# A change to a kernel

A Trainium2 kernel in raw Bass for eight cores. Each change is traced through the code before it is run; then its result is given, and at the end why.

## The inputs

From the reference program:

~~~python
kernel_name = 'mk_decoder_postln_d2_seqx_r8_d0ede3'
~~~

The reference program's inputs, by name, type and shape, before any split over the cores:

~~~text
x: float32 [16, 64, 512]
ctx_4096: float32 [16, 64, 512]
L0_attn_weight_qkv: float32 [6144, 512]
L0_attn_weight_proj: float32 [512, 4096]
L0_xattn_Wq: float32 [512, 512]
L0_xattn_bq: float32 [512]
L0_xattn_Wk: float32 [512, 512]
L0_xattn_bk: float32 [512]
L0_xattn_Wv: float32 [512, 512]
L0_xattn_bv: float32 [512]
L0_xattn_interference: float32 [16, 4, 4]
L0_xattn_amp: float32 [1]
L0_xattn_Wo: float32 [512, 512]
L0_xattn_bo: float32 [512]
L0_ffn_W_base: float32 [512, 512]
L0_ffn_b_base: float32 [512]
L0_ffn_W_router: float32 [8, 512]
L0_ffn_b_router: float32 [8]
L0_ffn_lora_A: float32 [8, 512, 16]
L0_ffn_lora_B: float32 [8, 16, 512]
L1_attn_Wq: float32 [4096, 512]
L1_attn_Wk: float32 [1024, 512]
L1_attn_Wv: float32 [1024, 512]
L1_attn_Wo: float32 [512, 4096]
L1_xattn_Wq: float32 [512, 512]
L1_xattn_bq: float32 [512]
L1_xattn_Wk: float32 [512, 128]
L1_xattn_bk: float32 [128]
L1_xattn_Wv: float32 [512, 128]
L1_xattn_bv: float32 [128]
L1_xattn_Wo: float32 [512, 512]
L1_xattn_bo: float32 [512]
L1_ffn_router_w: float32 [512, 16]
L1_ffn_router_b: float32 [16]
L1_ffn_router_bias: float32 [16]
L1_ffn_ew1: float32 [16, 512, 128]
L1_ffn_eb1: float32 [16, 128]
L1_ffn_ew2: float32 [16, 512, 128]
L1_ffn_eb2: float32 [16, 128]
L1_ffn_ew3: float32 [16, 128, 512]
L1_ffn_eb3: float32 [16, 512]
L1_ffn_sw1: float32 [512, 256]
L1_ffn_sb1: float32 [256]
L1_ffn_sw2: float32 [512, 256]
L1_ffn_sb2: float32 [256]
L1_ffn_sw3: float32 [256, 512]
L1_ffn_sb3: float32 [512]
~~~

## The kernel

This version passes the check below. Parts that the changes do not touch are left out, as marked.

~~~python
from contextlib import ExitStack
import numpy as np
import concourse.bass as bass
from concourse import mybir
F32 = mybir.dt.float32
F32R = mybir.dt.float32r
ALU = mybir.AluOpType
ACT = mybir.ActivationFunctionType
AX = mybir.AxisListType
CORES = 8
P = 128
SEQ_A, SEQ_B, DM = 16, 64, 512
BATCHES = SEQ_A // CORES
KC = DM // P
GROUPS, QPG, HD = 8, 4, 128
HEADS = GROUPS * QPG
SB = SEQ_B
KEYS = SEQ_A * SEQ_B
PAIR_KEYS = 2 * SEQ_A
PAIRS = SEQ_B // 2
QUARTERS = 4
QUARTER_PAIRS = PAIRS // QUARTERS
JS = PAIRS // 4
EPS = 1e-5
MASKED = -1e30
BLOCK = 1024
# ... lines 27 to 30 left out
def wait(engine, semaphore, value):
    if value > 0:
        engine.wait_ge(semaphore, value)
def three_pass(pe, out, s_hi, s_lo, m_hi, m_lo, start, stop):
    pe.matmul(out, s_hi, m_hi, start=start, stop=False, skip_group_check=True)
    pe.matmul(out, s_hi, m_lo, start=False, stop=False, skip_group_check=True)
    return pe.matmul(out, s_lo, m_hi, start=False, stop=stop, skip_group_check=True)
# ... lines 38 to 41 left out
class WeightStream:
    def __init__(self, nc, ctx, flat):
        self.nc, self.flat = nc, flat
        self.raw = ctx.enter_context(nc.sbuf_tensor("w_raw", [P, RAW_SLOTS, BLOCK], F32))
        self.w_hi = ctx.enter_context(nc.sbuf_tensor("w_hi", [P, SPLIT_SLOTS, BLOCK], F32R))
        self.w_lo = ctx.enter_context(nc.sbuf_tensor("w_lo", [P, SPLIT_SLOTS, BLOCK], F32R))
# ... lines 48 to 52 left out
    def block(self, width, used_by, split=False):
        n = len(self.widths)
        self.widths.append(width)
        self.used_by.append(used_by)
        self.offset.append(self.offset[-1] + P * width)
        if split:
            self.split_at[n] = len(self.split)
            self.split.append(n)
        return n
# ... lines 62 to 72 left out
    def high(self, act, n):
# ... lines 74 to 77 left out
        self.nc.scalar.copy(self.w_hi[:, m % SPLIT_SLOTS, 0:w], self.raw[:, n % RAW_SLOTS, 0:w]).then_inc(self.hi_done, 1)
# ... lines 79 to 91 left out
    def columns(self, n, start, stop):
        return self.raw[:, n % RAW_SLOTS, start:stop]
class Core:
    def __init__(self, nc, ctx, d):
        self.nc, self.d = nc, d
        sb = lambda name, shape, dt=F32: ctx.enter_context(nc.sbuf_tensor(name, shape, dt))
        self.stream = WeightStream(nc, ctx, d["weights"])
# ... lines 99 to 102 left out
        self.bank = ctx.enter_context(nc.psum_tensor("banks", [P, 8, 512], F32))
        self.sem = lambda name: nc.alloc_semaphore(name=name)
        self.norm_semaphores = [self.sem("norm_" + name) for name in Norm.NAMES]
        self.cross_semaphores = [self.sem("cross_" + name) for name in CrossAttention.NAMES]
        self.still = sb("still", [P, P])
        self.still_set = self.sem("still_set")
        self.eps = sb("eps", [P, 1])
        self.eps_set = self.sem("eps_set")
        self.ident_loaded = self.sem("ident_loaded")
        self.ctx_loaded = self.sem("ctx_loaded")
    def project(self, pe, out, blocks, n, start=True, stop=True, source=None, chunks=range(KC)):
        x = self.xT if source is None else source
        per_block = KC // len(blocks)
        for k in chunks:
            if k % per_block == 0:
                self.stream.ready(pe, blocks[k // per_block])
            col = k % per_block * n
            mm = pe.matmul(out, x[:, k, :], self.stream.columns(blocks[k // per_block], col, col + n),
                           start=start and k == 0, stop=stop and k == KC - 1, skip_group_check=True)
        return mm
    def busy(self, pe, b, n):
        for _ in range(n):
            pe.matmul(self.bank[:, b, 0:P], self.still[:], self.still[:], start=True, stop=True, skip_group_check=True)
    def residual(self, pe, out, start):
        return pe.matmul(out, self.ident[:], self.x[:], start=start, stop=False, skip_group_check=True)
class Norm:
    CHAIN = 6
    HALF = DM // 2
    NAMES = ("step", "dev_done", "normed", "turned", "x_front_done", "x_back_done")
    def __init__(self, core, ctx, name, i, out_bank, turn_banks, out_done):
        self.core, self.nc, self.i = core, core.nc, i
        sb = lambda n, shape: ctx.enter_context(core.nc.sbuf_tensor(f"{name}_{n}", shape, F32))
# ... lines 135 to 140 left out
    def rows(self, dve):
# ... lines 142 to 157 left out
        for h in range(2):
            half = slice(h * self.HALF, (h + 1) * self.HALF)
            nc.vector.tensor_scalar(x[:, half], self.out[:, half], self.mv[:, 0:1], self.rstd[:, 0:1],
                                    ALU.subtract, ALU.mult).then_inc(self.normed, 1)
    def root(self, act, after=None):
# ... lines 163 to 168 left out
    def turn(self, pe):
        for h in range(2):
            pe.wait_ge(self.normed, 2 * self.i + h + 1)
            for k in range(KC // 2):
                col = h * self.HALF + k * P
                mm = pe.transpose(self.turn_banks[h][:, k * P:(k + 1) * P], self.core.x[:, col:col + P], self.core.ident[:])
            mm.then_inc(self.turned, 1)
    def front(self, act):
        act.wait_ge(self.turned, 2 * self.i + 1)
        self.nc.scalar.copy(self.halves(self.core.xT, 0), self.turn_banks[0]).then_inc(self.x_front_done, 1)
# ... lines 179 to 184 left out
class Constants:
    def __init__(self, core, ctx, name, widths, rows={}):
        self.d = {n: core.d[f"{name}_{n}"] for n in widths}
        self.rows = rows
        self.tensors = {n: ctx.enter_context(core.nc.sbuf_tensor(f"{name}_{n}", [rows.get(n, P), w], F32)) for n, w in widths.items()}
        self.semaphore = core.sem(f"{name}_small_loaded")
        self.loaded = (self.semaphore, 16 * len(widths))
    def load(self, sp):
        for n, to in self.tensors.items():
            src = self.d[n]
            if n not in self.rows and src.shape[0] == 1:
                src = src.broadcast_to([P, src.shape[1]])
            sp.dma_start(to[:], src).then_inc(self.semaphore, 16)
    def __getitem__(self, n):
        return self.tensors[n]
class ColumnAttention:
    def __init__(self, core, ctx):
        self.core, self.nc = core, core.nc
        sb = lambda name, shape, dt=F32, where=ctx: where.enter_context(core.nc.sbuf_tensor(f"l0a_{name}", shape, dt))
        sem = lambda name: core.sem(f"l0a_{name}")
        self.mask = sb("mask", [P, P])
        self.sT = sb("sT", [P, 2, 2, P])
# ... lines 207 to 213 stand in the diff
        self.xkT = sb("xkT", [P, KC, KEYS])
# ... lines 215 to 227 stand in the diff
            if g == 0:
                self.wq[g] = [block(DM, (self.q_done, 1)) for _ in range(KC)]
                continue
            first = block(BLOCK, (self.q_done, g + 1))
# ... lines 232 to 238 stand in the diff
                self.wv.append(block(BLOCK, (self.o_done, g + 2)))
            if g > 0:
                self.wo[g - 1] = [block(BLOCK, (self.out_done, 2 * g - 1 + h), split=True) for h in range(2)]
        self.wo[GROUPS - 1] = [block(BLOCK, (self.out_done, 2 * GROUPS - 1 + h), split=True) for h in range(2)]
        self.last = (self.out_done, 2 * GROUPS)
    def sync(self, sp):
        core, d = self.core, self.core.d
        sp.dma_start(core.xT[:].rearrange("p k n -> p (k n)"), d["xqT"]).then_inc(self.xq_loaded, 16)
        core.stream.load(sp, self.wq[5][1] + 1)
        for k in range(KC):
            sp.dma_start(self.xkT[:, k, :], d["xkT"][:, k * KEYS:(k + 1) * KEYS]).then_inc(self.keys_loaded, 16)
        sp.dma_start(core.ident[:], d["ident"]).then_inc(core.ident_loaded, 16)
        sp.dma_start(self.mask[:], d["mask0"]).then_inc(self.mask_loaded, 16)
        core.stream.load(sp, self.wq[GROUPS - 1][1] + 1)
        sp.dma_start(core.x[:], d["x_rows"]).then_inc(self.x_loaded, 16)
# ... lines 254 to 259 stand in the diff
            wait(pe, self.qT_lo_done, g - 1)
            per_block = KC // len(self.wq[g])
            for k in range(KC):
                n = self.wq[g][k // per_block]
                if k % per_block == 0:
                    stream.ready(pe, n)
                for h in range(QPG):
                    col = k % per_block * DM + h * HD
                    mm = pe.matmul(bank[:, g % 2, h * P:(h + 1) * P], stream.columns(n, col, col + HD), core.xT[:, k, :],
                                   start=k == 0 and h == 0, stop=k == KC - 1, skip_group_check=True)
            mm.then_inc(self.q_done, 1)
        def absorb(g):
            pe.wait_ge(self.qT_lo_done, g + 1)
            stream.ready(pe, self.wk[g // 2])
            for c in range(KC):
                wait(pe, (self.qk_even_done, self.qk_odd_done)[c % 2], 2 * (g - 1) + c // 2 + 1)
                col = g % 2 * DM + c * P
                w_hi, w_lo = stream.halves(self.wk[g // 2], col, col + P)
# ... lines 278 to 286 stand in the diff
                                   start=c == 0, stop=c == KC - 1, skip_group_check=True, tile_position=(0, i * PAIR_KEYS))
            if j == 1:
                mm.then_inc(self.scores_done, 1)
        def turn_scores(q):
            if q == 0:
                pe.wait_ge(core.ident_loaded, 16)
            pe.wait_ge(self.masked, q + 1)
            wait(pe, self.shifted, q - 1)
            for j in range(2):
                mm = pe.transpose(bank[:, 2 + q % 2, j * P:(j + 1) * P], self.sT[:, q % 2, j, :], core.ident[:])
            mm.then_inc(self.scores_turned, 1)
        def turn_probs(q):
            pe.wait_ge(self.prob_ready, q + 1)
            for j in range(2):
                mm = pe.transpose(bank[:, self.prob_bank(q), j * P:(j + 1) * P],
# ... lines 302 to 329 stand in the diff
                               start=n == 0, stop=n == KC - 1, skip_group_check=True)
            mm.then_inc(self.o_done, 1)
        def output(g):
            pe.wait_ge(self.o_lo_done, g + 1)
            for h in range(QPG):
                if h % 2 == 0:
# ... lines 336 to 351 left out
        pe.wait_ge(self.qk_odd_done, 2 * GROUPS)
        scores(0, 0)
        scores(0, 1)
        for q in range(1, QUARTERS):
            scores(q, 0)
            turn_scores(q - 1)
# ... lines 358 to 384 stand in the diff
    def absorbed_keys(self, g, c):
        to = self.qk[:, c, :, QPG * g:QPG * (g + 1)]
        return to, self.core.bank[:, 4 + c, :].rearrange("p (h t) -> p t h", h=QPG)
    def next_outputs(self, g):
        blocks = [n for pair in self.wo.values() for n in pair]
        return blocks[2:3] if g == 0 else blocks[2 * g + 1:2 * g + 3]
    def scalar(self, act):
        nc, bank, stream = self.nc, self.core.bank, self.core.stream
        def read_absorbed(g):
            for c in (1, 3):
                act.wait_ge(self.absorbed, KC * g + c + 1)
                nc.scalar.copy(*self.absorbed_keys(g, c)).then_inc(self.qk_odd_done, 1)
        for g in range(GROUPS):
            act.wait_ge(self.q_done, g + 1)
            wait(act, self.absorbed, KC * (g - 1))
            nc.scalar.copy(self.qT_hi[:, g % 2], bank[:, g % 2, :]).then_inc(self.qT_hi_done, 1)
            if g % 2 == 0:
                stream.high(act, self.wk[g // 2])
            if g > 0:
                read_absorbed(g - 1)
        read_absorbed(GROUPS - 1)
        def exponent(q):
            act.wait_ge(self.shifted, q + 1)
# ... lines 408 to 429 stand in the diff
        for g in range(GROUPS):
            act.wait_ge(self.o_done, g + 1)
            wait(act, self.out_done, 2 * (g - 1))
            nc.scalar.copy(*self.by_row(self.oT_hi, g)).then_inc(self.o_hi_done, 1)
            for n in self.next_outputs(g):
                stream.high(act, n)
    def vector_queries(self, dve):
        nc, bank, stream = self.nc, self.core.bank, self.core.stream
# ... lines 438 to 451 left out
    def vector_softmax(self, dve):
        nc, bank = self.nc, self.core.bank
        def mask_scores(q):
            dve.wait_ge(self.scores_done, q + 1)
            wait(dve, self.scores_turned, q - 1)
            nc.vector.tensor_tensor(self.sT[:, q % 2], bank[:, q % 2, 0:2 * P].rearrange("p (j n) -> p j n", j=2),
                                    bcast(self.mask[:], 1, 2), ALU.add).then_inc(self.masked, 1)
        def shift(q):
            scores = bank[:, 2 + q % 2, 0:2 * P].rearrange("p (a b) -> p a b", b=PAIR_KEYS)
            dve.wait_ge(self.scores_turned, q + 1)
            nc.vector.tensor_reduce(self.top[:, q], scores, AX.X, ALU.max).then_inc(self.top_done, 1)
            dve.wait_ge(self.top_done, q + 1)
            nc.vector.tensor_tensor(self.prob[:, q], scores, bcast(self.top[:, q], 2, PAIR_KEYS), ALU.subtract).then_inc(self.shifted, 1)
        def row_totals(q):
            dve.wait_ge(self.exp_done, q + 1)
# ... lines 467 to 503 stand in the diff
        for n in self.wo[0]:
            stream.low(dve, n)
        for g in range(GROUPS):
            dve.wait_ge(self.o_hi_done, g + 1)
            to, src = self.by_row(self.oT_lo, g)
            nc.vector.tensor_tensor(to, src, self.by_row(self.oT_hi, g)[0].bitcast(F32), ALU.subtract).then_inc(self.o_lo_done, 1)
            for n in self.next_outputs(g):
                stream.low(dve, n)
# ... lines 512 to 518 stand in the diff
class CrossAttention:
    NAMES = ("mix_step", "k_done", "v_done", "q_done", "v_read", "kT_done", "vT_done", "qT_done", "k_mixed", "v_mixed", "q_mixed", "k_ready",
             "q_ready", "zeroed", "v_masked", "scores_done", "top_done", "shifted", "exp_done", "total_done",
             "inv_done", "prob_ready", "prob_turned", "probT_ready", "av_done", "o_done", "out_done",
             "x_biased")
    def __init__(self, core, ctx, name, mixed, before, small, mix=None):
        self.core, self.nc, self.mixed, self.before, self.small, self.mix = core, core.nc, mixed, before, small, mix
# ... lines 526 to 531 left out
        sb = lambda n, shape, dt=F32: ctx.enter_context(core.nc.sbuf_tensor(f"{name}_{n}", shape, dt))
# ... lines 533 to 539 left out
        self.probT = sb("probT", [P, 2, 4, P])
# ... lines 541 to 548 left out
        (self.mix_step, self.k_done, self.v_done, self.q_done, self.v_read, self.kT_done, self.vT_done, self.qT_done, self.k_mixed, self.v_mixed,
         self.q_mixed, self.k_ready, self.q_ready, self.zeroed, self.v_masked, self.scores_done, self.top_done, self.shifted,
         self.exp_done, self.total_done, self.inv_done, self.prob_ready, self.prob_turned, self.probT_ready, self.av_done,
         self.o_done, self.out_done, self.x_biased) = core.cross_semaphores
        self.once, self.past, self.norm = (1, 0, 0) if mixed else (2, DM // 32 // 2, 3)
        block = core.stream.block
        self.wk = [block(BLOCK, (self.k_done, self.once)) for _ in range(2)]
        self.wv = [block(BLOCK, (self.v_done, self.once)) for _ in range(2)] if mixed else [block(KC * P, (self.v_done, self.once))]
        self.wq = [block(BLOCK, (self.q_done, self.once)) for _ in range(2)]
        self.wo = [block(BLOCK, (self.out_done, self.once)) for _ in range(2)]
        self.last = (self.out_done, self.once)
    def unit(self, w, i):
        return w // 2, slice(w // 2 * self.unit_rows, (w // 2 + 1) * self.unit_rows), 2 * (w % 2) + i
    def project_turned(self, pe, b, blocks, source, chunks=range(KC)):
        for k in chunks:
            if k % 2 == 0:
                self.core.stream.ready(pe, blocks[k // 2])
            for f in range(KC):
                col = k % 2 * DM + f * P
                mm = pe.matmul(self.core.bank[:, b, f * P:(f + 1) * P], self.core.stream.columns(blocks[k // 2], col, col + P),
                               source[:, k, :], start=k == 0 and f == 0, stop=k == KC - 1, skip_group_check=True)
        return mm
    def project_keys(self, pe):
        core = self.core
# ... lines 573 to 575 left out
        core, bank = self.core, self.core.bank
# ... lines 577 to 582 left out
    def mix_keys(self, pe):
        bank = self.core.bank
        pe.wait_ge(self.mix_step, 1 + 2 * KC)
        pe.wait_ge(self.kT_done, self.once)
        for c in range(KC):
            mm = pe.matmul(bank[:, 0, c * P:(c + 1) * P], self.mix[:, c, :], self.KT[:, c, :], start=True, stop=True, skip_group_check=True)
        mm.then_inc(self.k_mixed, 1)
    def mix_values(self, pe):
        bank = self.core.bank
        pe.wait_ge(self.vT_done, self.once)
        for c in range(KC):
            mm = pe.matmul(bank[:, 6, c * P:(c + 1) * P], self.VT[:, c, :], self.mix[:, c, :], start=True, stop=True, skip_group_check=True)
        mm.then_inc(self.v_mixed, 1)
    def tensor(self, pe):
        core, bank = self.core, self.core.bank
        queries = self.Qmix if self.mixed else self.QT
        pP, pO = bank[:, 4, :], bank[:, 6, :].rearrange("p (c n) -> p c n", c=KC)
        def scores(w):
            wait(pe, self.shifted, self.past + w - 3)
            for i in range(2):
                _, r, c = self.unit(w, i)
                for b in range(2):
                    mm = pe.matmul(bank[b * SB:(b + 1) * SB, w % 4, i * 4 * SB:(i + 1) * 4 * SB],
                                   queries[r, c, b * SB:(b + 1) * SB], self.Kmask[r, c, :, b * SB:(b + 1) * SB],
                                   start=True, stop=True, skip_group_check=True, tile_position=(r.start, b * SB))
            mm.then_inc(self.scores_done, 1)
        def turn_probs(w):
            pe.wait_ge(self.prob_ready, self.past + w + 1)
            wait(pe, self.probT_ready, self.past + w)
            for i in range(4):
                mm = pe.transpose(pP[:, i * P:(i + 1) * P], self.prob[:, w % 4, 2 * i:2 * i + 2, :].rearrange("p a b -> p (a b)"), core.ident[:])
            mm.then_inc(self.prob_turned, 1)
        def attend(w):
# ... lines 616 to 618 left out
            for i in range(2):
                _, r, c = self.unit(w, i)
                for b in range(2):
                    for pair in range(2):
                        col = pair * DM + c * P
                        mm = pe.matmul(pO[r, c, b * SB:(b + 1) * SB], self.Vmask[:, b, col + r.start:col + r.stop],
                                       self.probT[:, w % 2, 2 * i + pair, b * SB:(b + 1) * SB],
                                       start=pair == 0, stop=pair == 1, skip_group_check=True, tile_position=(0, r.start))
            mm.then_inc(self.av_done, 1)
        self.project_turned(pe, 2, self.wq, core.xT).then_inc(self.q_done, 1)
        if self.mixed:
# ... lines 630 to 632 left out
            for c in range(KC):
                mm = pe.matmul(bank[:, 7, c * P:(c + 1) * P], self.mix[:, c, :], self.QT[:, c, :], start=True, stop=True, skip_group_check=True)
# ... lines 635 to 655 left out
        nc, bank, stream = self.nc, self.core.bank, self.core.stream
# ... lines 657 to 666 left out
    def scalar_values(self, act):
        nc = self.nc
        act.wait_ge(self.zeroed, self.once)
        act.wait_ge(*((self.v_mixed, 1) if self.mixed else (self.v_read, 1)))
        for b in range(2):
            for m2 in range(2):
                ins = nc.scalar.copy(*self.masked_v(b, m2))
        ins.then_inc(self.v_masked, 1)
    def masked_v(self, b, m2):
        D, width = self.D, DM + 2 * self.D
        rows = self.Vmask[m2 * SB:(m2 + 1) * SB, b, D * m2:D * m2 + 2 * width]
        to = rows.rearrange("p (pair q) -> p pair q", pair=2)[:, :, 0:DM].rearrange("p pair (k r) -> p pair k r", r=4 * D)
        if self.mixed:
            v = self.core.bank[b * SB:(b + 1) * SB, 6, :]
            src = v.rearrange("p (k pair m d) -> p pair k m d", pair=2, m=2, d=D)[:, :, :, m2]
# ... lines 682 to 684 left out
        return to[:, :, :, 0:D], src
    def scalar(self, act):
        nc, core, bank, stream = self.nc, self.core, self.core.bank, self.core.stream
# ... lines 688 to 690 left out
        def read_probT(w):
            act.wait_ge(self.prob_turned, self.past + w + 1)
            wait(act, self.av_done, self.past + w - 1)
            nc.scalar.copy(self.probT[:, w % 2].rearrange("p i n -> p (i n)"), bank[:, 4, :]).then_inc(self.probT_ready, 1)
        def exponent(w):
            act.wait_ge(self.shifted, self.past + w + 1)
            nc.scalar.activation(self.prob[:, w % 4], self.prob[:, w % 4], ACT.Exp, scale=self.scale).then_inc(self.exp_done, 1)
        for w in range(3):
            exponent(w)
        for w in range(self.W):
            read_probT(w)
            if w + 3 < self.W:
                exponent(w + 3)
        act.wait_ge(self.av_done, self.past + self.W)
        nc.scalar.copy(self.oT[:].rearrange("p c n -> p (c n)"), bank[:, 6, :]).then_inc(self.o_done, 1)
    def vector_context(self, dve):
        nc, bank = self.nc, self.core.bank
# ... lines 708 to 716 left out
        nc, core = self.nc, self.core
# ... lines 718 to 726 left out
    def add_bias(self, to, b, i):
        return self.nc.vector.tensor_tensor(to[:], self.core.bank[:, b, :].rearrange("p (c n) -> p c n", c=KC),
                                            bcast(self.biases[:, i], 2, P), ALU.add)
    def vector(self, dve):
        nc, core, bank = self.nc, self.core, self.core.bank
# ... lines 732 to 736 left out
        def soften(ahead, behind):
# ... lines 738 to 741 left out
            if behind is not None:
                dve.wait_ge(self.exp_done, self.past + behind + 1)
                nc.vector.tensor_reduce(self.total[:, behind % 4], self.prob[:, behind % 4], AX.X, ALU.add).then_inc(self.total_done, 1)
            if behind is not None:
                dve.wait_ge(self.total_done, self.past + behind + 1)
                wait(dve, self.prob_ready, self.past + behind - 3)
                nc.vector.reciprocal(self.inv[:, behind % 4], self.total[:, behind % 4]).then_inc(self.inv_done, 1)
            if ahead is not None:
                dve.wait_ge(self.top_done, self.past + ahead + 1)
                wait(dve, self.prob_turned, self.past + ahead - 3)
                nc.vector.tensor_tensor(self.prob[:, ahead % 4], scores, bcast(self.top[:, ahead % 4], 2, SB),
                                        ALU.subtract).then_inc(self.shifted, 1)
        for w in range(self.W + 1):
            soften(w if w < self.W else None, w - 1 if w > 0 else None)
    def gpsimd(self, pool, norm_before):
        nc, core, stream = self.nc, self.core, self.core.stream
        pool.wait_ge(*self.before)
        nc.gpsimd.memset(self.Vmask[:], 0.0).then_inc(self.zeroed, 1)
# ... lines 760 to 762 left out
        for w in range(self.W):
            pool.wait_ge(self.inv_done, self.past + w + 1)
            nc.gpsimd.tensor_tensor(self.prob[:, w % 4], self.prob[:, w % 4], bcast(self.inv[:, w % 4], 2, SB),
                                    ALU.mult).then_inc(self.prob_ready, 1)
class LowRankExperts:
    def __init__(self, core, ctx, name, before, small):
        self.core, self.nc, self.before, self.small = core, core.nc, before, small
        sb = lambda n, shape, dt=F32: ctx.enter_context(core.nc.sbuf_tensor(f"{name}_{n}", shape, dt))
        sem = lambda n: core.sem(f"{name}_{n}")
# ... lines 772 to 776 left out
        (self.x_biased, self.low_rank_done, self.step, self.hw_done, self.hw_turned, self.hwT_done,
         self.base_done, self.out_done) = map(sem, names)
        block = core.stream.block
        self.w_low = [block(BLOCK, (self.low_rank_done, 1))]
        self.w_base = [block(BLOCK, (self.base_done, 1)) for _ in range(2)]
        self.w_up = block(DM, (self.out_done, 1))
        self.last = (self.out_done, 1)
    def tensor(self, pe):
        core, bank, stream = self.core, self.core.bank, self.core.stream
# ... lines 786 to 793 left out
        pe.matmul(bank[:, 7, :], self.hwT[:], stream.columns(self.w_up, 0, DM), start=False, stop=True,
                  skip_group_check=True).then_inc(self.out_done, 1)
    def scalar(self, act):
        nc, bank = self.nc, self.core.bank
        act.wait_ge(self.hw_turned, 1)
        nc.scalar.copy(self.hwT[:], bank[:, 1, 0:P]).then_inc(self.hwT_done, 1)
    def vector(self, dve):
        nc, bank = self.nc, self.core.bank
# ... lines 802 to 818 left out
        nc, core = self.nc, self.core
# ... lines 820 to 822 left out
class RowAttention:
    NQK = (QPG + 1) * P
    def __init__(self, core, ctx, before, small):
        self.core, self.nc, self.before, self.small = core, core.nc, before, small
        sb = lambda name, shape, dt=F32: ctx.enter_context(core.nc.sbuf_tensor(f"l1a_{name}", shape, dt))
        sem = lambda name: core.sem(f"l1a_{name}")
# ... lines 829 to 834 left out
        self.probT = sb("probT", [P, 2, 2, P])
        self.oT_hi, self.oT_lo = [sb(n, [P, 2, QPG, P], F32R) for n in ("oT_hi", "oT_lo")]
        names = ("mask_rounded", "wq_used", "proj_done", "rope_read", "rope_done", "v_done", "scores_done", "top_done", "shifted", "exp_done",
                 "total_done", "inv_done", "prob_ready", "prob_turned", "probT_done", "av_done", "o_hi_done", "o_lo_done", "out_done")
        (self.mask_rounded, self.wq_used, self.proj_done, self.rope_read, self.rope_done, self.v_done, self.scores_done, self.top_done, self.shifted,
         self.exp_done, self.total_done, self.inv_done, self.prob_ready, self.prob_turned, self.probT_done, self.av_done,
         self.o_hi_done, self.o_lo_done, self.out_done) = map(sem, names)
        block = core.stream.block
        self.wq, self.wkv, self.wo = {}, {}, {}
        for g in range(GROUPS + 2):
            if g < GROUPS:
                self.wq[g] = [block(BLOCK, (self.wq_used, 2 * g + h + 1)) for h in range(2)]
                self.wkv[g] = block(BLOCK, (self.proj_done, g + 1))
            if g >= 2:
                self.wo[g - 2] = [block(BLOCK, (self.out_done, 2 * (g - 2) + h + 1), split=True) for h in range(2)]
# ... lines 850 to 853 left out
    def tensor(self, pe, cross):
        core, bank, stream = self.core, self.core.bank, self.core.stream
        def project(g):
            to, n = self.projected(g), self.NQK
            before = {1: 0, 2: 1}.get(g, g)
            wait(pe, self.rope_read, before)
            wait(pe, self.v_done, before)
            for k in range(KC):
                if k % 2 == 0:
                    stream.ready(pe, self.wq[g][k // 2])
                for h in range(QPG):
                    col = k % 2 * DM + h * HD
                    mm = pe.matmul(to[:, h * P:(h + 1) * P], stream.columns(self.wq[g][k // 2], col, col + HD), core.xT[:, k, :],
                                   start=k == 0 and h == 0, stop=k == KC - 1, skip_group_check=True)
# ... lines 868 to 870 left out
            for k in range(KC):
                col = k * 2 * HD
                pe.matmul(to[:, n - P:n], stream.columns(self.wkv[g], col, col + HD), core.xT[:, k, :],
                          start=k == 0, stop=k == KC - 1, skip_group_check=True)
                mm = pe.matmul(to[:, n:n + HD], core.xT[:, k, :], stream.columns(self.wkv[g], col + HD, col + 2 * HD),
                               start=False, stop=k == KC - 1, skip_group_check=True)
            mm.then_inc(self.proj_done, 1)
        def scores(g):
            pe.wait_ge(self.rope_done, g + 1)
            wait(pe, self.shifted, g)
# ... lines 881 to 889 left out
        def turn_probs(g):
            pe.wait_ge(self.prob_ready, g + 1)
            wait(pe, self.probT_done, g)
# ... lines 893 to 895 left out
            mm.then_inc(self.prob_turned, 1)
        def attend(g):
            pe.wait_ge(self.probT_done, g + 1)
            pe.wait_ge(self.v_done, max(g + 1, 2))
            wait(pe, self.o_lo_done, g)
            for b in range(2):
                for odd in range(2):
                    rows = slice(odd * SB, (odd + 1) * SB)
                    to = bank[:, 2 + odd, 0:2 * P].rearrange("p (j b n) -> p j b n", j=2, b=2)[:, :, b, :]
# ... lines 905 to 941 left out
    def scalar(self, act, cross):
        nc, bank, stream = self.nc, self.core.bank, self.core.stream
        def read_v(g):
            act.wait_ge(self.rope_read, g + 1)
            wait(act, self.av_done, 2 * (g - 2))
# ... lines 947 to 949 left out
            nc.scalar.copy(self.v[SB:P, g % 3, 1, :], v[0:SB]).then_inc(self.v_done, 1)
        def read_attended(g):
            act.wait_ge(self.av_done, 2 * (g + 1))
            wait(act, self.out_done, 2 * (g - 1))
            nc.scalar.copy(*self.attended(self.oT_hi, g)).then_inc(self.o_hi_done, 1)
        act.wait_ge(*self.small.loaded)
        nc.scalar.copy(self.mask_r[:], self.small["mask"][:])
        nc.scalar.copy(self.ident_r[:], self.core.ident[:]).then_inc(self.mask_rounded, 1)
        read_v(0)
        read_v(1)
        for g in range(GROUPS):
            if g > 0:
                read_attended(g - 1)
            act.wait_ge(self.shifted, g + 1)
# ... lines 964 to 966 left out
            act.wait_ge(self.prob_turned, g + 1)
            wait(act, self.av_done, 2 * (g - 1))
            nc.scalar.copy(self.probT[:, g % 2].rearrange("p j n -> p (j n)"), bank[:, 5, 0:2 * P]).then_inc(self.probT_done, 1)
# ... lines 970 to 974 left out
    def vector(self, dve, cross):
        nc, bank, stream = self.nc, self.core.bank, self.core.stream
        mid, times = HD // 2, 2 * (QPG + 1)
        def rope(g):
            dve.wait_ge(self.proj_done, g + 1)
            wait(dve, self.rope_done, g - 1)
# ... lines 981 to 985 left out
        def low_attended(g):
            dve.wait_ge(self.o_hi_done, g + 1)
            to, src = self.attended(self.oT_lo, g)
            nc.vector.tensor_tensor(to, src, self.attended(self.oT_hi, g)[0].bitcast(F32), ALU.subtract).then_inc(self.o_lo_done, 1)
# ... lines 990 to 992 left out
        for g in range(GROUPS):
# ... lines 994 to 999 left out
            wait(dve, self.prob_turned, g - 1)
            nc.vector.tensor_tensor(self.prob[:, g % 2], scores, bcast(self.top[:, g % 2], 2, SB), ALU.subtract).then_inc(self.shifted, 1)
            dve.wait_ge(self.exp_done, g + 1)
            nc.vector.tensor_reduce(self.total[:, g % 2], self.prob[:, g % 2], AX.X, ALU.add).then_inc(self.total_done, 1)
            dve.wait_ge(self.total_done, g + 1)
            wait(dve, self.prob_ready, g - 1)
            nc.vector.reciprocal(self.inv[:, g % 2], self.total[:, g % 2]).then_inc(self.inv_done, 1)
# ... lines 1007 to 1011 left out
    def gpsimd(self, pool):
        nc = self.nc
        def rope_add(g):
            pool.wait_ge(self.rope_read, g + 1)
            wait(pool, self.scores_done, g - 1)
# ... lines 1017 to 1019 left out
        for g in range(GROUPS):
            pool.wait_ge(self.inv_done, g + 1)
            nc.gpsimd.tensor_tensor(self.prob[:, g % 2], self.prob[:, g % 2], bcast(self.inv[:, g % 2], 2, SB),
                                    ALU.mult).then_inc(self.prob_ready, 1)
            if g + 2 < GROUPS:
                rope_add(g + 2)
class RoutedExperts:
    STEPS = 1 + E1 // QUAD
    def __init__(self, core, ctx, name, before, small):
        self.core, self.nc, self.before, self.small = core, core.nc, before, small
        sb = lambda n, shape, dt=F32: ctx.enter_context(core.nc.sbuf_tensor(f"{name}_{n}", shape, dt))
        sem = lambda n: core.sem(f"{name}_{n}")
# ... lines 1032 to 1041 left out
        (self.x_biased, self.r_done, self.step, self.exp_done, self.gate_turned, self.gateT_read, self.h_done,
         self.a1_done, self.a2_done, self.silu_done, self.hid_done, self.h_turned, self.hT_done, self.y_done) = map(sem, names)
        block = core.stream.block
# ... lines 1045 to 1053 left out
    def columns(self, s):
        return (slice(0, 2 * P), 2 * P) if s == 0 else (slice(2 * P + (s - 1) * DM, 2 * P + s * DM), DM)
    def tensor(self, pe):
        core, bank, stream = self.core, self.core.bank, self.core.stream
        def hidden(s):
            wait(pe, self.a1_done, s - 1)
            wait(pe, self.a2_done, s - 1)
# ... lines 1061 to 1065 left out
        def turn_hidden(s):
            pe.wait_ge(self.hid_done, s + 1)
            wait(pe, self.hT_done, s - 1)
# ... lines 1069 to 1099 left out
    def scalar(self, act):
        nc, bank = self.nc, self.core.bank
        act.wait_ge(self.step, 3)
        nc.scalar.activation(self.score[:], self.score[:], ACT.Exp).then_inc(self.exp_done, 1)
        for s in range(self.STEPS):
# ... lines 1105 to 1108 left out
            wait(act, self.y_done, s - 1)
            nc.scalar.copy(self.hT[:, s % 2, 0:n], bank[:, 4 + s % 2, 0:n]).then_inc(self.hT_done, 1)
            if s == 1:
                act.wait_ge(self.gate_turned, 1)
                nc.scalar.copy(self.gateT[:], bank[0:E1, 6, P:2 * P]).then_inc(self.gateT_read, 1)
    def vector(self, dve):
        nc, bank = self.nc, self.core.bank
# ... lines 1116 to 1128 left out
        def biased(s):
            col, n = self.columns(s)
            h1, h2 = (bank[:, 0, 0:n], bank[:, 0, n:2 * n]) if s == 0 else (bank[:, s % 2, :], bank[:, 2 + s % 2, :])
            dve.wait_ge(self.h_done, 2 * s + 2)
            wait(dve, self.hid_done, s - 1)
            nc.vector.tensor_tensor(self.a1[:, s % 2, 0:n], h1, self.b1[:, col], ALU.add).then_inc(self.a1_done, 1)
            nc.vector.tensor_tensor(self.a2[:, s % 2, 0:n], h2, self.b2[:, col], ALU.add).then_inc(self.a2_done, 1)
        def product(s):
            dve.wait_ge(self.silu_done, s + 1)
            dve.wait_ge(self.a2_done, s + 1)
            wait(dve, self.h_turned, s - 1)
# ... lines 1140 to 1176 left out
        nc, core = self.nc, self.core
# ... lines 1178 to 1180 left out
def build(nc, d, out):
    with ExitStack() as ctx:
        core = Core(nc, ctx, d)
# ... lines 1184 to 1209 left out
        stored = core.sem("stored")
        stream = core.stream
# ... lines 1212 to 1403 left out
def _lay_out(inputs):
# ... lines 1405 to 1409 left out
    for layer in range(2):
        o, to = f"L{layer}_xattn_", f"x{layer}_"
# ... lines 1412 to 1435 left out
def kernel(**inputs):
# ... lines 1437 to 1445 left out
    rows = [res["out_0_dram"].reshape(BATCHES, SEQ_B, DM) for res in r.results]
    return np.concatenate(rows, axis=0)
~~~

## The check

Each version is built for the chip and then run in the instruction-level simulator with its race detector on. The run must end, and the outputs must be finite and agree with the reference within bounds. A version can fail by a data race, a semaphore race, a deadlock, NaN or inf, wrong values, a read of memory that it has not written, or a refusal by the build. The simulator fills memory that was never written with NaN and refuses most reads of bytes that still belong to an earlier tile.

## Change 1, to the kernel above

~~~diff
--- before.py
+++ after.py
@@ -207,7 +207,7 @@
         self.prob = sb("prob", [P, QUARTERS, QUARTER_PAIRS, PAIR_KEYS])
         self.top, self.total, self.inv = [sb(n, [P, QUARTERS, QUARTER_PAIRS]) for n in ("top", "total", "inv")]
         self.oT_hi, self.oT_lo = [sb(n, [P, 2, QPG, P], F32R) for n in ("oT_hi", "oT_lo")]
-        self.pbd = sb("pbd", [P, JS, 2, P])
+        self.probT = sb("probT", [P, JS, P])
         with ExitStack() as early:
             self.qk = sb("qk", [P, KC, P, HEADS], F32, early)
         self.u = sb("u", [P, KC, HEADS, P])
@@ -215,13 +215,13 @@
         self.qT_hi, self.qT_lo = [sb(n, [P, 2, QPG * P], F32R) for n in ("qT_hi", "qT_lo")]
         names = ("xq_loaded", "mask_loaded", "keys_loaded", "x_loaded", "q_done", "qT_hi_done", "qT_lo_done", "absorbed",
                  "qk_even_done", "qk_odd_done", "scores_done", "masked", "scores_turned", "top_done", "shifted", "exp_done",
-                 "total_done", "inv_done", "prob_ready", "zeroed", "prob_turned", "pbd_front_done", "pbd_back_done",
+                 "total_done", "inv_done", "prob_ready", "prob_turned", "probT_done",
                  "u_front_done", "u_back_done", "o_done", "o_hi_done", "o_lo_done", "out_done")
         (self.xq_loaded, self.mask_loaded, self.keys_loaded, self.x_loaded, self.q_done, self.qT_hi_done, self.qT_lo_done, self.absorbed,
          self.qk_even_done, self.qk_odd_done, self.scores_done, self.masked, self.scores_turned, self.top_done, self.shifted, self.exp_done,
-         self.total_done, self.inv_done, self.prob_ready, self.zeroed, self.prob_turned, self.pbd_front_done, self.pbd_back_done,
+         self.total_done, self.inv_done, self.prob_ready, self.prob_turned, self.probT_done,
          self.u_front_done, self.u_back_done, self.o_done, self.o_hi_done, self.o_lo_done, self.out_done) = map(sem, names)
-        self.averaged = {b: sem(f"averaged{b}") for b in (4, 5, 6, 7)}
+        self.averaged = [sem(f"averaged{i}") for i in range(4)]
         block = core.stream.block
         self.wq, self.wk = {}, {}
         for g in range(GROUPS):
@@ -232,7 +232,7 @@
             if g % 2 == 1:
                 self.wk[g // 2] = block(BLOCK, (self.absorbed, KC * (g + 1)), split=True)
             self.wq[g] = [first, block(BLOCK, (self.q_done, g + 1))]
-        self.rows = [block(BLOCK, (self.averaged[5], 2 * (i + 1))) for i in range(JS // 2)]
+        self.rows = [block(BLOCK, (self.averaged[3], 2 * (i + 1))) for i in range(JS // 2)]
         self.wv, self.wo = [], {}
         for g in range(GROUPS):
             if g % 2 == 0:
@@ -254,6 +254,8 @@
         sp.dma_start(core.ctx_raw[:].rearrange("p k n -> p (k n)"), d["ctxT"]).then_inc(core.ctx_loaded, 16)
     def prob_bank(self, q):
         return (4, 5, 0, 1)[q]
+    def average_bank(self, j, i):
+        return i if j >= 2 and j % 2 == 0 else 4 + i
     def tensor(self, pe):
         core, bank, stream = self.core, self.core.bank, self.core.stream
         def query(g):
@@ -278,9 +280,9 @@
                 three_pass(pe, bank[:, 4 + c, :], w_hi, w_lo, self.qT_hi[:, g % 2], self.qT_lo[:, g % 2], True, True).then_inc(self.absorbed, 1)
         def scores(q, j):
             wait(pe, self.masked, q - 1)
-            for i in range(4):
-                pair = QUARTER_PAIRS * q + 4 * j + i
-                for c in range(KC):
+            for c in range(KC):
+                for i in range(4):
+                    pair = QUARTER_PAIRS * q + 4 * j + i
                     mm = pe.matmul(bank[i * PAIR_KEYS:(i + 1) * PAIR_KEYS, q % 2, j * P:(j + 1) * P],
                                    self.xkT[:, c, pair * PAIR_KEYS:(pair + 1) * PAIR_KEYS],
                                    self.qk[:, c, 4 * pair:4 * pair + 4, :].rearrange("p t h -> p (t h)"),
@@ -302,28 +304,31 @@
                                   self.prob[:, q, 4 * j:4 * j + 4, :].rearrange("p a b -> p (a b)"), core.ident[:])
             mm.then_inc(self.prob_turned, 1)
         def average(j):
+            pe.wait_ge(self.probT_done, j // 2 + 1 if j < 2 else max(j // 2 + 1, QUARTERS if j == 2 else 0))
             if j % 2 == 0:
-                pe.wait_ge(self.pbd_front_done, j // 2 + 1)
-                pe.wait_ge(self.pbd_back_done, j // 2 + 1)
                 stream.ready(pe, self.rows[j // 2])
-            for c in (2, 3, 0, 1):
-                for r in range(2):
-                    b, rows = 4 + 2 * (c // 2) + r, slice(64 * r, 64 * (r + 1))
-                    if c % 2 == 0:
-                        wait(pe, self.u_back_done if c == 2 else self.u_front_done, 2 * (j - 1) + r + 1)
-                    col = j % 2 * DM + c * P
-                    mm = pe.matmul(bank[:, b, c % 2 * 2 * P:(c % 2 + 1) * 2 * P], stream.columns(self.rows[j // 2], col, col + P)[rows],
-                                   self.pbd[rows, j].rearrange("p i n -> p (i n)"), start=True, stop=True,
-                                   skip_group_check=True, tile_position=(64 * r, 0))
-                    if c % 2 == 1:
-                        mm.then_inc(self.averaged[b], 1)
+            if j == 2:
+                pe.wait_ge(self.shifted, QUARTERS)
+            else:
+                read = 1 if j == 1 else j - 1
+                wait(pe, self.u_front_done, 2 * read if j > 0 else 0)
+                wait(pe, self.u_back_done, 2 * read if j > 0 else 0)
+            for c in range(KC):
+                for i in range(4):
+                    rows, col = slice(i * PAIR_KEYS, (i + 1) * PAIR_KEYS), j % 2 * DM + c * P
+                    mm = pe.matmul(bank[:, self.average_bank(j, i), c * P:(c + 1) * P],
+                                   stream.columns(self.rows[j // 2], col, col + P)[rows], self.probT[rows, j, :],
+                                   start=c == 0, stop=c == KC - 1, skip_group_check=True, tile_position=(i * PAIR_KEYS, 0))
+                    if c == KC - 1:
+                        mm.then_inc(self.averaged[i], 1)
         def values(g):
             wait(pe, self.o_lo_done, g - 1)
             if g % 2 == 0:
                 stream.ready(pe, self.wv[g // 2])
+            if g == 0:
+                pe.wait_ge(self.u_back_done, 2 * JS)
+                pe.wait_ge(self.u_front_done, 2 * JS)
             for n, k in enumerate((2, 3, 0, 1)):
-                if g == 0 and k % 2 == 0:
-                    pe.wait_ge(self.u_back_done if k == 2 else self.u_front_done, 2 * JS)
                 col = g % 2 * DM + k * P
                 mm = pe.matmul(bank[:, g % 2, :], stream.columns(self.wv[g // 2], col, col + P),
                                self.u[:, k, QPG * g:QPG * (g + 1), :].rearrange("p h n -> p (h n)"),
@@ -358,27 +363,25 @@
             if q >= 2:
                 turn_probs(q - 2)
             scores(q, 1)
+        turn_scores(3)
+        average(0)
         turn_probs(2)
-        average(0)
-        turn_scores(3)
-        for j in range(1, 4):
-            average(j)
         turn_probs(3)
-        for j in range(4, JS):
+        for j in range(1, JS):
             average(j)
         pe.wait_ge(self.x_loaded, 16)
+        pe.wait_ge(self.u_back_done, 2 * (JS - 1))
         core.residual(pe, bank[:, 2, :], True)
         values(0)
         for g in range(GROUPS):
             if g + 1 < GROUPS:
                 values(g + 1)
             output(g)
-    def diagonal(self, q, i):
-        r = slice(i * PAIR_KEYS, (i + 1) * PAIR_KEYS)
-        return self.pbd[r, 2 * q:2 * q + 2, i % 2, :], self.core.bank[r, self.prob_bank(q), 0:2 * P].rearrange("p (j n) -> p j n", j=2)
-    def averages(self, j, c, r):
-        to = self.u[:, c:c + 2, :, 16 * j + 8 * r:16 * j + 8 * (r + 1)]
-        return to, self.core.bank[:, 4 + 2 * (c // 2) + r, :].rearrange("p (c n h) -> p c h n", c=2, h=HEADS)
+    def turned_probs(self, q):
+        return self.probT[:, 2 * q:2 * q + 2, :], self.core.bank[:, self.prob_bank(q), 0:2 * P].rearrange("p (j n) -> p j n", j=2)
+    def averages(self, j, i):
+        to = self.u[:, :, :, 16 * j + 4 * i:16 * j + 4 * (i + 1)]
+        return to, self.core.bank[:, self.average_bank(j, i), :].rearrange("p (c n h) -> p c h n", c=KC, h=HEADS)
     def by_row(self, oT, g):
         to = oT[:, g % 2].rearrange("p h (s b) -> p h s b", s=BATCHES)
         return to, self.core.bank[:, g % 2, :].rearrange("p (h b s) -> p h s b", h=QPG, s=BATCHES)
@@ -408,22 +411,20 @@
             nc.scalar.activation(self.prob[:, q], self.prob[:, q], ACT.Exp, scale=float(HD) ** -0.5).then_inc(self.exp_done, 1)
         def read_probs(q):
             act.wait_ge(self.prob_turned, q + 1)
-            nc.scalar.copy(*self.diagonal(q, 0))
-            nc.scalar.copy(*self.diagonal(q, 1)).then_inc(self.pbd_front_done, 1)
+            nc.scalar.copy(*self.turned_probs(q)).then_inc(self.probT_done, 1)
         def read_averages(j):
-            for r in range(2):
-                act.wait_ge(self.averaged[4 + r], j + 1)
-                nc.scalar.copy(*self.averages(j, 0, r)).then_inc(self.u_front_done, 1)
-        act.wait_ge(self.zeroed, 1)
-        for q in range(3):
+            for i in (0, 1):
+                act.wait_ge(self.averaged[i], j + 1)
+                nc.scalar.copy(*self.averages(j, i)).then_inc(self.u_front_done, 1)
+        exponent(0)
+        for q in range(1, QUARTERS):
             exponent(q)
-            read_probs(q)
+            if q < 3:
+                read_probs(q - 1)
         read_averages(0)
-        exponent(3)
-        for j in range(1, 4):
-            read_averages(j)
+        read_probs(2)
         read_probs(3)
-        for j in range(4, JS):
+        for j in range(1, JS):
             read_averages(j)
         for n in self.wo[0]:
             stream.high(act, n)
@@ -467,37 +468,19 @@
             nc.vector.tensor_reduce(self.total[:, q], self.prob[:, q], AX.X, ALU.add).then_inc(self.total_done, 1)
             dve.wait_ge(self.total_done, q + 1)
             nc.vector.reciprocal(self.inv[:, q], self.total[:, q]).then_inc(self.inv_done, 1)
-        def read_probs(q):
-            dve.wait_ge(self.prob_turned, q + 1)
-            nc.vector.tensor_copy(*self.diagonal(q, 2))
-            nc.vector.tensor_copy(*self.diagonal(q, 3)).then_inc(self.pbd_back_done, 1)
         def read_averages(j):
-            for r in range(2):
-                dve.wait_ge(self.averaged[6 + r], j + 1)
-                nc.vector.tensor_copy(*self.averages(j, 2, r)).then_inc(self.u_back_done, 1)
+            for i in (2, 3):
+                dve.wait_ge(self.averaged[i], j + 1)
+                nc.vector.tensor_copy(*self.averages(j, i)).then_inc(self.u_back_done, 1)
         dve.wait_ge(self.mask_loaded, 16)
-        dve.wait_ge(self.zeroed, 1)
         mask_scores(0)
         shift(0)
-        row_totals(0)
-        mask_scores(1)
-        shift(1)
-        read_probs(0)
-        row_totals(1)
-        mask_scores(2)
-        shift(2)
-        read_probs(1)
-        row_totals(2)
-        mask_scores(3)
-        read_probs(2)
-        read_averages(0)
-        shift(3)
-        read_averages(1)
-        row_totals(3)
-        read_averages(2)
-        read_averages(3)
-        read_probs(3)
-        for j in range(4, JS):
+        for q in range(1, QUARTERS):
+            mask_scores(q)
+            row_totals(q - 1)
+            shift(q)
+        row_totals(QUARTERS - 1)
+        for j in range(JS):
             read_averages(j)
     def vector_values(self, dve):
         nc, stream = self.nc, self.core.stream
@@ -512,7 +495,6 @@
     def gpsimd(self, pool):
         nc = self.nc
         nc.gpsimd.memset(self.core.eps[:], EPS).then_inc(self.core.eps_set, 1)
-        nc.gpsimd.memset(self.pbd[:], 0.0).then_inc(self.zeroed, 1)
         for q in range(QUARTERS):
             pool.wait_ge(self.inv_done, q + 1)
             nc.gpsimd.tensor_tensor(self.prob[:, q], self.prob[:, q], bcast(self.inv[:, q], 2, PAIR_KEYS), ALU.mult).then_inc(self.prob_ready, 1)
~~~

### Trace

1. Hunks in order.
 - `pbd` [P,8,2,128] becomes `probT` [P,8,128]; `zeroed`, `pbd_front_done` and `pbd_back_done` give way to `probT_done`; `averaged` becomes a list of four.
 - `rows` blocks are released by `averaged[3]`.
 - `average_bank` puts `average(j)` in banks 0-3 for j = 2, 4, 6 and in banks 4-7 otherwise.
 - `scores` swaps its c and i loops.
 - `average` runs four 32-row tiles, one bank each, with new waits; `values(0)` takes both u waits first.
 - The PE tail order changes: `turn_scores(3)`, `average(0)`, `turn_probs(2)`, `turn_probs(3)`, then `average(1..7)`, with one wait before the residual.
 - `turned_probs` and `averages` are new views; the ACT and DVE orders change; the Pool memset of `pbd` goes.

2. Space and removed waits. `probT` takes 4 KiB per partition against 8 KiB, so space shrinks. `zeroed` was waited on by ACT and DVE, and both waits leave with the memset. The zeros served the block diagonal; `probT` is copied whole by `turned_probs(q)`, 2q:2q+2 for q = 0..3, which covers j = 0..7. No unwritten bytes are read.

3. `scores`, loops swapped. For c = 0, i = 0..3 each matmul starts a group in its own 32-partition quadrant of bank q%2. Does interleaving clear another group's bits? The Trainium skill's PSUM page puts the zero region at bank times quadrants written, so the four groups are independent. When j = 1 starts, the j = 0 group in that quadrant has ended. This closes.

4. `average` arithmetic and flags. Stationary is rows 32i..32i+32 of a weight column block, moving is `probT[rows, j, :]` [32,128], output is 128 partitions by 128 columns of bank `average_bank(j, i)`. Only c = 0 has `start`; c = 1..3 land on other columns whose bits that start cleared, so they overwrite. The four row tiles go to four different banks, as the PSUM page demands of row tiles. `averages` reads (c n h) with n = 4, h = 32 into u columns 16j+4i..+4; for j = 7, i = 3 that ends at 128. Values agree with the old layout by pair.

5. Banks before `average(0)`. PE order by hand:
 - scores(0,0), scores(0,1)
 - scores(1,0), turn_scores(0), scores(1,1)
 - scores(2,0), turn_scores(1), turn_probs(0) into bank 4, scores(2,1)
 - scores(3,0), turn_scores(2), turn_probs(1) into bank 5, scores(3,1)
 - turn_scores(3), then `average(0)` into banks 4, 5, 6, 7.

 `prob_bank` returns `(4, 5, 0, 1)[q]`, so banks 4 and 5 hold turned probabilities that ACT must copy out first. Is each copy known to be finished?

6. Bank 4. `average(0)` waits `probT_done` at `j // 2 + 1` = 1, which is `read_probs(0)`. Closed for bank 4.

7. Bank 5. Its reader is `read_probs(1)` on ACT, `nc.scalar.copy(*self.turned_probs(q)).then_inc(self.probT_done, 1)`, raising the count to 2. `average(0)` asks only for 1. The u waits have value 0 at j = 0, which `wait` skips. What remains is an indirect order, so the waits PE has met by then are listed.
 - `turn_probs(1)`: `prob_ready` 2, from `inv_done` 2, from `row_totals(1)`, from `exp_done` 2, which is `exponent(1)`.
 - `turn_scores(3)`: `masked` 4 and `shifted` 2.
 - `stream.ready(pe, self.rows[0])`: lines left out, but by its name and use it concerns the block's load; this load's slot release comes from earlier PE work.

8. Can `masked` 4 carry ACT past `read_probs(1)`? ACT order is exponent(0), exponent(1), read_probs(0), exponent(2), read_probs(1), exponent(3), read_averages(0), read_probs(2), read_probs(3). DVE order is mask 0, shift 0, mask 1, row_totals 0, shift 1, mask 2, row_totals 1, shift 2, mask 3, row_totals 2, shift 3, row_totals 3. Before `mask_scores(3)` the latest ACT event DVE has waited on is `exp_done` 2. Both `exponent(2)` and `read_probs(1)` are later on ACT. The first signal from ACT after `read_probs(1)` is `exp_done` 4, reaching PE only through `prob_ready` 4 at `turn_probs(3)`, after `average(0)`.

9. So the i = 1 matmul of `average(0)`, c = 0, writes bank 5 columns 0:128 of all partitions, while `read_probs(1)` reads bank 5 columns 0:256 with nothing ordering them. In the old order `turn_probs(2)` stood before `average(0)`; its `prob_ready` 3 needed `exp_done` 3, which ACT then raised after `read_probs(1)`. Both the swap on PE and the moved `read_probs` on ACT removed that chain. By the PSUM page, a TensorE write with a ScalarE read of one bank and quadrant is also a collision.

10. Remaining banks. `turn_probs(2)` overwrites bank 0, whose mask read is within `masked` 4; `turn_probs(3)` overwrites bank 1 likewise. `average(1)` waits for 2 on both u counts, which frees banks 4-7. `average(2)` takes banks 0-3 behind `probT_done` 4 and `shifted` 4, covering banks 2 and 3 as read by `shift`. `average(3)` waits for 4 (j = 1 read), `average(4)` for 6 (j = 2 read), `average(7)` for 12 (j = 5 read, the last use of banks 4-7). The residual in bank 2 waits `u_back_done` 14, which includes j = 6, i = 2. `values(0)` waits 16 on both. All close.

11. Deadlock. `average(0)` needs only `probT_done` 1. ACT reaches `read_averages(0)` after `exponent(3)`, which needs `shifted` 4, from `turn_scores(3)`, already ahead on PE. `row_totals(3)` gets `exp_done` 4 before DVE's first `read_averages`. `turn_probs(3)` gets `prob_ready` 4, and `average(2)` follows `read_probs(3)`. No cycle.

12. u over the freed `qk`. The first u write follows `averaged[0]` 1, raised by PE after `scores(3, 1)`; matmuls complete in order, so `qk` reads are over. The `averaged[3]` release covers the last tile of each j.

13. Weighing. The one fault is the unordered write of bank 5 by `average(0)` against ACT's `read_probs(1)`. The missing order exists on every schedule, so a detector that follows semaphores should report it, even where timing would keep values right. The run is forecast to fail as a data race.

Verdict before the run: it fails with a data race (chance of passing: 5 in 100).

### Result

The version failed with a data race.

~~~text
PsumBankConflict: PSUM bank conflict (core 0): PE WRITE(banks) and the earlier Activation READ(banks) both use PSUM bank 5, partitions 0-31, and nothing orders them: the earlier instruction is Activation instruction #33 and engine PE is only synchronized with Activation instructions through #31.
Prior Instruction I-2383 : ACT TensorCopy wait:S[l0a_prob_turned]>=2 out=[dt.float32@l0a_probT_set+256:[[1024, 128], [1, 256]]] in=[dt.float32@banks_set+2560:[[4096, 128], [1, 256]]]  update:S[l0a_probT_done]++1
Current Instruction I-814 :  PE Matmult out=[dt.float32@banks_set+2560:[[4096, 128], [1, 128]]] in=[dt.float32@l0a_probT_set+32768:[[1024, 32], [1, 128]], dt.float32@w_raw_set+360448:[[11264, 32], [1, 128]]] start_tensor_calc=True stop_tensor_calc=False tile_size=(32, 128) tile_position=(32, 0) 
~~~

## Trying a fix

Steps 7 to 9 found this fault. Activation instruction #33 is `read_probs(1)`, waiting `prob_turned` 2 and reading `banks_set+2560`, bank 5. The PE matmul at `tile_position=(32, 0)` is `average(0)`, i = 1. Its `probT_done` 1 reaches only #31, `read_probs(0)`; a count of 2 is needed.

~~~diff
--- before.py
+++ after.py
@@ -305,5 +305,5 @@
             mm.then_inc(self.prob_turned, 1)
         def average(j):
-            pe.wait_ge(self.probT_done, j // 2 + 1 if j < 2 else max(j // 2 + 1, QUARTERS if j == 2 else 0))
+            pe.wait_ge(self.probT_done, 2 if j < 2 else QUARTERS)
             if j % 2 == 0:
                 stream.ready(pe, self.rows[j // 2])
~~~

Count 2 comes from `read_probs(1)`, so banks 4 and 5 are both read before `average(0)` writes. No deadlock: `turn_probs(1)` and `turn_scores(2)` precede the wait on PE, and ACT needs only those before that copy. Later `probT_done` increments stay in ACT order. From j = 2 the count 4 was already demanded at j = 2. The recounted waits for banks 0 to 7 hold; left-out lines and numeric layout are the remaining risk. Chance of passing: 91 in 100.

The patched version passed the check.

The run confirms that count 2 orders `read_probs(1)` before `average(0)` and that no second fault shows in the simulator; the patched version was not run on a chip. It cures the fault. The first matmul, i = 0 with c = 0, now waits too, though it writes bank 4; a wait for 2 just before the first i = 1 matmul would order bank 5 as well. At j = 1 and j = 3 to 5 the raised counts add no order, since PE has already waited for the same count.

## Why change 1 failed

The deciding rule is that a PE write and an ACT read of one PSUM bank in the same 32-partition quadrant need an order. It comes from the message and the Trainium skill's PSUM page. Before the change, `turn_probs(2)` ahead of `average(0)` supplied it, since ACT ran `read_probs(1)` before `exponent(2)`. A chip is exposed too: that page gives an error and wrong data when the two overlap, and the write can replace unread probabilities.

The trace in hindsight. The forecast before the first run was right. Steps 7 to 9 decided it: the count of 1, the ACT order, and the missing path from `read_probs(1)` to PE. Step 7 passed over `stream.ready`, whose lines are left out, with a guess from its name; the message settles that it gave no order. Step 11's "needs only `probT_done` 1" leaves out the same call, which `average(0)` also makes. The closures in steps 10 to 12 are supported by the patched version's pass, as far as the simulator goes. The trace named no second fault, and none showed.

To carry over. When a change reorders work on two engines and reuses PSUM banks, list the last readers of every bank the moved write touches, and check that a wait, direct or by way of other engines, orders the write after each of them, not just after the copy that supplies the operand.
